# A change to a kernel

A Trainium2 kernel in raw Bass. Each change is traced through the code before it is run; then its result is given, and at the end why.

## The inputs

The reference program's inputs, by name, type and shape:

~~~text
L0_attn_a_hidden_states: float32 [1, 1024, 512]
L0_attn_a_w_qkv: float32 [768, 512]
L0_attn_a_b_qkv: float32 [768]
L0_attn_a_w_dense: float32 [512, 512]
L0_attn_a_b_dense: float32 [512]
L0_attn_b_Wqkv: float32 [512, 384]
L0_attn_b_bqkv: float32 [384]
L0_attn_b_Wo: float32 [128, 512]
L0_attn_b_bo: float32 [512]
L0_ffn_W_up: float32 [512, 512]
L0_ffn_gate_w: float32 [4, 512]
L0_ffn_expert_bias: float32 [4]
L0_ffn_lora_A: float32 [4, 8, 512]
L0_ffn_lora_B: float32 [4, 512, 8]
L1_attn_a_Wq: float32 [512, 4096]
L1_attn_a_bq: float32 [4096]
L1_attn_a_Wk: float32 [512, 1024]
L1_attn_a_bk: float32 [1024]
L1_attn_a_Wv: float32 [512, 1024]
L1_attn_a_bv: float32 [1024]
L1_attn_a_Wo: float32 [4096, 512]
L1_attn_a_bo: float32 [512]
L1_attn_b_w_qkv: float32 [768, 512]
L1_attn_b_b_qkv: float32 [768]
L1_attn_b_w_dense: float32 [512, 512]
L1_attn_b_b_dense: float32 [512]
L1_ffn_gate_w: float32 [16, 512]
L1_ffn_bias: float32 [16]
L1_ffn_Wg: float32 [16, 256, 512]
L1_ffn_Wu: float32 [16, 256, 512]
L1_ffn_Wd: float32 [16, 512, 256]
L1_ffn_Sg: float32 [256, 512]
L1_ffn_Su: float32 [256, 512]
L1_ffn_Sd: float32 [512, 256]
~~~

## The kernel

This version passes the check below. Parts that the changes do not touch are left out, as marked.

~~~python
from collections import Counter
from contextlib import ExitStack, contextmanager
import concourse.bass as bass
from concourse import mybir
ALU = mybir.AluOpType
ACT = mybir.ActivationFunctionType
F32 = mybir.dt.float32
F32R = mybir.dt.float32r
BF16 = mybir.dt.bfloat16
U32 = mybir.dt.uint32
AX_X = mybir.AxisListType.X
P = 128
T = 1024
NT = T // P
H = 512
KC = H // P
HALF = T // 2
BLK = HALF // P
EPS = 1e-5
BIG = 1e30
LOWEST = -3e38
NH, NKV, HD = 32, 8, 16
GH = NH // NKV
QKV = (NH + 2 * NKV) * HD
NQK = NH + NKV
SLOTS = P // HD
D = 128
SCALE = float(D) ** -0.5
NE0, RANK = 4, 8
ZR = NE0 * RANK
NE, INNER, TOPK = 16, 256, 4
# ... lines 32 to 35 left out
def banks_of(qt):
    return qt // BLK + 1
BANKS_BEFORE = [sum(banks_of(q) for q in range(qt)) for qt in range(NT + 1)]
@contextmanager
def stage(nc, name):
    sems = []
    with ExitStack() as scope:
        def sb(n, shape, dt=F32, at=scope):
            return at.enter_context(nc.sbuf_tensor(f"{name}_{n}", shape, dt))
        def sem(n):
            sems.append(nc.alloc_semaphore(f"{name}_{n}"))
            return sems[-1]
# ... lines 48 to 50 left out
class Shared:
    def __init__(self, nc, ctx):
# ... lines 53 to 55 left out
        self.ident, self.ident_b = sb("ident", [P, P]), sb("ident_b", [P, P], BF16)
        self.ones = sb("ones", [P, H])
        self.mask_b = sb("mask_b", [P, P], BF16)
        self.later = sb("later", [P, HALF], BF16)
# ... lines 60 to 63 left out
        self.pair = [ctx.enter_context(nc.psum_tensor(f"pair{i}", [P, 2 * HALF], F32)) for i in range(2)]
# ... lines 65 to 67 left out
class SmallExperts:
    def __init__(self, nc, scope):
# ... lines 70 to 73 left out
        self.loaded, self.b_loaded = nc.alloc_semaphore("lora_loaded"), nc.alloc_semaphore("lora_b_loaded")
        self.filled = nc.alloc_semaphore("lora_filled")
class OneHead:
    def __init__(self, nc, scope, d):
# ... lines 78 to 82 left out
        self.w_loaded, self.loaded = nc.alloc_semaphore("one_w_loaded"), nc.alloc_semaphore("one_loaded")
# ... lines 84 to 90 left out
    def __init__(self, sb, sem, depth=2):
# ... lines 92 to 122 left out
        mm = pe.transpose(g.bank(4 + t % 2)[:, k * P:(k + 1) * P], n.xn[:, t % n.depth, k * P:(k + 1) * P], g.ident[:, :])
    mm.then_inc(n.turned, 1)
def keep_busy(pe, g, bank, n):
    for _ in range(n):
        pe.matmul(g.bank(bank), g.ident_b[:, :], g.later[:, :], start=True, stop=True)
def turned_row(g, t):
    return g.bank(4 + t % 2).rearrange("p (k t) -> p k t", k=KC)
def output_bias(pool, g, n, bd, loaded, count, biased):
    pool.wait_ge(loaded, count)
    for t in range(NT):
        pool.wait_ge(n.row_ready, t + 1)
        pool.tensor_tensor(g.x[:, t, :], g.x[:, t, :], bd[:, :], ALU.add).then_inc(biased, 1)
def constants(nc, g, d):
    with stage(nc, "const") as (sb, sem):
        done = sem("done")
        loaded = [sem(f"loaded{t}") for t in range(NT)]
        with nc.Block() as block:
# ... lines 140 to 149 left out
            def _(pool):
                pool.memset(g.ident[:, :], 0.0).then_inc(done, 1)
                pool.memset(g.mask_b[:, :], 0.0).then_inc(done, 1)
                pool.memset(g.ones[:, :], 1.0).then_inc(done, 1)
                pool.memset(g.later[:, :], 0.0).then_inc(done, 1)
                pool.wait_ge(done, 4)
                pool.affine_select(out=g.ident[:, :], in_=g.ident[:, :], compare_op=ALU.not_equal, fill=1.0,
                                   base=0, pattern=[[-1, P]], channel_multiplier=1).then_inc(done, 1)
                pool.affine_select(out=g.mask_b[:, :], in_=g.mask_b[:, :], compare_op=ALU.is_ge, fill=BIG,
                                   base=0, pattern=[[-1, P]], channel_multiplier=1).then_inc(done, 1)
                pool.affine_select(out=g.later[:, HALF - P:HALF], in_=g.later[:, HALF - P:HALF], compare_op=ALU.is_ge,
                                   fill=BIG, base=0, pattern=[[-1, P]], channel_multiplier=1).then_inc(done, 1)
                pool.wait_ge(done, 7)
                pool.tensor_copy(g.ident_b[:, :], g.ident[:, :]).then_inc(done, 1)
                pool.wait_ge(done, 8)
def fills():
    out = []
    for qt in range(NT):
        for part in range(banks_of(qt)):
            w = min(HALF, (qt + 1) * P - part * HALF)
            n = max(1, min(GH, HALF // w))
            out += [(qt, part, j, n, w) for j in range(0, GH, n)]
    return out
def groups():
    return [(c, kt) for c in range(2) for kt in range(0, BLK * (c + 1), 2)]
FILLS, GROUPS = fills(), groups()
NF, NG = len(FILLS), len(GROUPS)
NF0 = sum(f[0] < BLK for f in FILLS)
NU = NG * GH
GROUPS_BEFORE = (0, sum(c == 0 for c, _ in GROUPS), NG)
def first_query(c, kt):
    return max(0, kt - BLK * c) * P
ORDER16 = (
    "f",
    "s f s f f s f s f f w w f v",
    "s s f f X R X X w X f f s w s f f",
    "s f s f f s f w s T",
    "s w f f s f f s f w s x x f f x r x w",
# ... lines 188 to 216 left out
def projected(rest):
    def tile(t):
        return [("Z", t, k) for k in range(KC)]
    first = [("Y", 0), ("Y", 1), *tile(0), ("Y", 2), *tile(1), ("Y", 3), *tile(2), *tile(3)]
    out = []
    for n, s in enumerate(rest):
        out.append(s)
        if n >= 1 and first:
            out.append(first.pop(0))
    out += first[:2] + [("T", NKV - 1, 1)] + first[2:4]
    out += [("Y", BLK), *first[4:], ("Y", BLK + 1)]
# ... lines 228 to 230 left out
def steps16():
    out = []
    weighed = 0
    for kv in range(NKV):
        count = Counter()
        for token in " ".join(ORDER16).split():
            n = count[token]
            count[token] += 1
            if token == "s":
                out.append(("S", kv, n))
            elif token == "f" and kv + 1 < NKV:
                out.append(("F", kv + 1, n))
            elif token == "r" and kv + 1 < NKV:
                out.append(("R", kv + 1, 0))
            elif token == "x" and kv + 1 < NKV:
# ... lines 246 to 250 left out
            elif token == "w" and (kv or n >= 2):
                out.append(("W", *divmod(weighed // 2, NG), weighed % 2))
# ... lines 253 to 259 left out
    at = out.index(("T", NKV - 1, 0)) + 1
    return out[:at] + projected(out[at:] + [("W", NKV - 1, NG - 1, 0), ("W", NKV - 1, NG - 1, 1)])
STEPS16 = steps16()
BANK16, BEFORE16 = {}, {}
def banks16():
    last = {}
    loop = [s for s in STEPS16 if s[0] in "FRTY" or s[0] == "Z" and s[2] == 0]
    for banks, uses in ((TURN_BANKS[0:2], FIRST_FILLS), (TURN_BANKS, loop)):
        for n, s in enumerate(uses):
# ... lines 269 to 278 left out
class Heads16:
    def __init__(self, sb, sem):
# ... lines 281 to 286 left out
        self.bd = sb("bd", [P, H])
        self.v = sb("v", [P, NT, NKV, HD])
# ... lines 289 to 291 left out
        self.qkT = sb("qkT", [P, NQK, T], BF16)
        self.least = sb("least", [P, 2, NT, GH])
# ... lines 294 to 302 left out
        self.probsT = sb("probsT", [P, 2, GH, 2 * HALF])
# ... lines 304 to 308 left out
        self.tables_loaded, self.out_loaded = sem("tables_loaded"), sem("out_loaded")
        self.qkv_read, self.rope_step, self.split1 = sem("qkv_read"), sem("rope_step"), sem("split1")
        self.rest1_ready, self.rest2_ready, self.stack_ready = sem("rest1_ready"), sem("rest2_ready"), sem("stack_ready")
        self.stackT_ready, self.stackT_copied, self.vg_ready = sem("stackT_ready"), sem("stackT_copied"), sem("vg_ready")
        self.fill_ready, self.fill_read, self.least_ready = sem("fill_ready"), sem("fill_read"), sem("least_ready")
        self.parts_ready, self.seen_ready, self.probs_ready = sem("parts_ready"), sem("seen_ready"), sem("probs_ready")
        self.parts_step, self.most_turned, self.most_copied = sem("parts_step"), sem("most_turned"), sem("most_copied")
        self.slots_ready = sem("slots_ready")
        self.pv_ready, self.ctxT_ready, self.ctx_turned = sem("pv_ready"), sem("ctxT_ready"), sem("ctx_turned")
        self.rsum_ready, self.ctx_ready, self.ctxT2_ready = sem("rsum_ready"), sem("ctx_ready"), sem("ctxT2_ready")
        self.oT_ready, self.out_ready, self.biased = sem("oT_ready"), sem("out_ready"), sem("biased")
        self.added = sem("added")
def attention16(nc, g, d, name, first):
    with stage(nc, name) as (sb, sem):
        ln = Normalisation(sb, sem)
        pad_row, pad_step = sb("pad_row", [P, H]), sem("pad_step")
        a = Heads16(sb, sem)
        with nc.Block() as block:
            @block.sync
            def _(sp):
# ... lines 329 to 332 left out
                sp.dma_start(a.wd[:, :, :], d[name + "_wd"]).then_inc(a.out_loaded, 16)
                sp.dma_start(a.bd[:, :], d[name + "_bd"].partition_broadcast(P)).then_inc(a.out_loaded, 16)
                if first:
# ... lines 336 to 348 left out
            def _(pool):
# ... lines 350 to 355 left out
                def split_most(kv, c):
                    tiles = slice(c * BLK, (c + 1) * BLK)
                    first = 5 * (2 * kv + c)
                    ones = g.ones[:, 0:BLK * GH].rearrange("p (t j) -> p t j", t=BLK)
                    pool.wait_ge(a.least_ready, kv * 2 + c + 1)
                    if kv:
                        pool.wait_ge(a.most_turned, 2 * (kv - 1) + c + 1)
                    pool.tensor_tensor(a.most[:, :, :], a.zero[:, :].rearrange("p (t j) -> p t j", t=BLK),
                                       a.least[:, 0, tiles, :], ALU.subtract).then_inc(a.parts_step, 1)
                    pool.wait_ge(a.parts_step, first + 1)
                    pool.tensor_tensor(a.parts[:, tiles, :, 0], a.most[:, :, :], ones, ALU.mult).then_inc(a.parts_step, 1)
                    pool.wait_ge(a.parts_step, first + 2)
                    pool.tensor_tensor(a.most_rest[:, :, :], a.most[:, :, :], a.parts[:, tiles, :, 0], ALU.subtract)\
                        .then_inc(a.parts_step, 1)
                    pool.wait_ge(a.parts_step, first + 3)
                    pool.tensor_tensor(a.parts[:, tiles, :, 1], a.most_rest[:, :, :], ones, ALU.mult)\
                        .then_inc(a.parts_step, 1)
                    pool.wait_ge(a.parts_step, first + 4)
                    pool.tensor_tensor(a.parts[:, tiles, :, 2], a.most_rest[:, :, :], a.parts[:, tiles, :, 1], ALU.subtract)\
                        .then_inc(a.parts_step, 1)
                    pool.wait_ge(a.parts_step, first + 5)
                    pool.sem_inc(a.parts_ready, 1)
                if first:
                    pool.memset(pad_row[:, :], 0.0).then_inc(pad_step, 1)
                    pool.memset(g.lora.bm[:, :], 0.0).then_inc(g.lora.filled, 1)
                pool.wait_ge(ln.row_ready, NT)
                pool.memset(a.vg[:, :, :, :], 0.0).then_inc(a.vg_ready, 1)
                pool.wait_ge(a.vg_ready, 1)
                pool.memset(a.vg[:, :, :, HD:HD + 1], 1.0).then_inc(a.vg_ready, 1)
                pool.memset(a.stacks[:, :, :, 6:8, :], 0.0).then_inc(a.slots_ready, 1)
                pool.memset(a.parts[:, :, :, :], 0.0).then_inc(a.slots_ready, 1)
                pool.memset(a.zero[:, :], 0.0).then_inc(a.slots_ready, 1)
                pool.wait_ge(a.slots_ready, 3)
                pool.memset(a.stacks[:, :, NH:NQK, 6, 0:3], 1.0).then_inc(a.slots_ready, 1)
                for token, n in opening16("POOL"):
                    if token == "p":
                        second_rest(n)
                    elif token == "s":
                        split_most(0, 0)
                for kv in range(NKV):
                    for c in range(2):
                        if kv or c:
                            split_most(kv, c)
                output_bias(pool, g, ln, a.bd, a.out_loaded, 32, a.biased)
            @block.scalar
            def _(act):
                def row_copy(t):
                    act.wait_ge(ln.turned, t + 1)
                    act.activation(a.xT[:, :, t * P:(t + 1) * P], turned_row(g, t), ACT.Copy).then_inc(a.xT_ready, 1)
                def row_evac(kv, c, j):
                    act.wait_ge(a.most_turned, 2 * kv + c + 1)
                    act.activation(a.qkT[KS:P, kv * GH + j, c * HALF:(c + 1) * HALF],
                                   g.bank(BANK16["R", kv, c])[32 * j:32 * j + 32, :], ACT.Copy).then_inc(a.most_copied, 1)
                def exponentials(kv, n):
                    i, j = divmod(n, GH)
                    c, kt = GROUPS[i]
                    w = sum(HALF - first_query(c, k) for k in (kt, kt + 1))
                    act.wait_ge(a.seen_ready, kv * NU + n + 1)
                    if kv * NG + i >= 2:
                        act.wait_ge(a.pv_ready, 2 * (kv * NG + i - 1))
                    act.activation(a.probsT[:, i % 2, j, 0:w], g.pair[n % 2][:, 0:w], ACT.Exp, scale=-1.0)\
                        .then_inc(a.probs_ready, 1)
# ... lines 418 to 429 left out
                def first_parts(t):
# ... lines 431 to 435 left out
                    act.activation(stack[:, NH:NQK, 1:6:2, :],
                                   rc[:, NH:NQK, :].unsqueeze(2).to_broadcast([P, NKV, 3, HD]), ACT.Copy)\
                        .then_inc(a.split1, 1)
                def stack_copy(m):
                    t, n = divmod(m, 5)
                    act.wait_ge(a.stackT_ready, m + 1)
                    act.activation(a.qkT[:, 8 * n:8 * n + 8, t * P:(t + 1) * P],
# ... lines 443 to 453 left out
                for s in STEPS16:
                    if s[0] == "S":
# ... lines 456 to 463 left out
            def _(pe):
                def qkv(m):
                    t, part = divmod(m, 4)
                    lo, hi, b = ((0, H, 0), (H, QKV, 1))[part // 2]
                    if part == 0:
# ... lines 469 to 472 left out
                    for k in range(KC // 2 * (part % 2), KC // 2 * (part % 2 + 1)):
                        mm = pe.matmul(g.bank(2 * (t % 2) + b)[:, 0:hi - lo], a.xT[:, k, t * P:(t + 1) * P],
                                       a.w[:, k, lo:hi], start=(k == 0), stop=(k == KC - 1))
                    if part % 2:
                        mm.then_inc(a.qkv_ready, 1)
                def turn_stack(m):
                    t, n = divmod(m, 5)
# ... lines 480 to 485 left out
                    for i in range(8):
                        mm = pe.transpose(g.bank(6 + m % 2).bitcast(BF16)[:, i * P:(i + 1) * P],
                                          a.stacks[:, t % 2, 8 * n + i, :, :].rearrange("p s d -> p (s d)"),
                                          g.ident_b[:, :])
# ... lines 490 to 494 left out
                def bank_free(step):
# ... lines 496 to 504 left out
                    elif before:
                        pe.wait_ge(a.added, before[1] + 1)
                def fill(kv, f):
                    qt, part, first, heads, w = FILLS[f]
                    bank_free(("F", kv, f))
                    to = g.bank(BANK16["F", kv, f])
                    for i in range(heads):
                        o, k = i * w, part * HALF
                        masked = part == banks_of(qt) - 1 and heads > 1
                        mm = pe.matmul(to[:, o:o + w], a.qkT[0:KS, kv * GH + first + i, qt * P:(qt + 1) * P],
                                       a.qkT[0:KS, kv + NH, k:k + w], start=True, stop=not masked)
                        if masked:
                            mm = pe.matmul(to[:, o + w - P:o + w], g.ident_b[:, :], g.mask_b[:, :],
                                           start=False, stop=True)
                    mm.then_inc(a.fill_ready, 1)
                def seen(kv, n):
                    i, j = divmod(n, GH)
                    c, pair = GROUPS[i]
                    u = kv * NU + n
                    if u >= 2:
                        pe.wait_ge(a.probs_ready, u - 1)
                    pe.wait_ge(a.most_copied, row_number(kv, c, j) + 1)
                    o = 0
                    for kt in (pair, pair + 1):
                        q = first_query(c, kt)
                        out = g.pair[n % 2][:, o:o + HALF - q]
                        diagonal = kt >= BLK * c
                        mm = pe.matmul(out, a.qkT[:, kv + NH, kt * P:(kt + 1) * P],
                                       a.qkT[:, kv * GH + j, c * HALF + q:(c + 1) * HALF], start=True, stop=not diagonal)
                        if diagonal:
                            mm = pe.matmul(out[:, 0:P], g.mask_b[:, :], g.ident_b[:, :], start=False, stop=True)
                        o += HALF - q
                    mm.then_inc(a.seen_ready, 1)
                def row(kv, c):
                    pe.wait_ge(a.parts_ready, 2 * kv + c + 1)
                    bank_free(("R", kv, c))
                    to = g.bank(BANK16["R", kv, c])
                    for i in range(BLK):
                        mm = pe.matmul(to[:, i * P:(i + 1) * P], a.parts[:, c * BLK + i, :, :].rearrange("p j s -> p (j s)"),
                                       g.ident_b[:, :], start=True, stop=True)
                    mm.then_inc(a.most_turned, 1)
                def weigh(kv, i, half):
                    c, pair = GROUPS[i]
                    pe.wait_ge(a.probs_ready, kv * NU + (i + 1) * GH)
                    if i == 0 and not half:
                        pe.wait_ge(a.vg_ready, kv + 3)
                    if i in GROUPS_BEFORE and not half and 2 * kv + c:
                        pe.wait_ge(a.ctxT_ready, 2 * kv + c)
                    kt = pair + half
                    q = first_query(c, kt)
                    o = half * (HALF - first_query(c, pair))
                    for j in range(GH):
                        mm = pe.matmul(g.bank(6)[32 * j:32 * j + 32, q:HALF], a.vg[:, kv % 2, kt, :],
                                       a.probsT[:, i % 2, j, o:o + HALF - q], start=kt == 0,
                                       stop=kt == BLK * (c + 1) - 1)
# ... lines 560 to 567 left out
                def turn_o(t):
                    pe.wait_ge(a.ctx_ready, 2 * (NKV - 1) + t // BLK + 1)
# ... lines 570 to 574 left out
                def project(t, k):
                    if k == 0:
                        pe.wait_ge(a.out_loaded, 32)
# ... lines 578 to 583 left out
                for token, n in opening16("PE"):
# ... lines 585 to 590 left out
                    elif token == "f":
                        pe.wait_ge(a.xT_ready, NT)
                        pe.wait_ge(a.stackT_copied, 5 * (FILLS[n][0] + 1))
                        fill(0, n)
# ... lines 595 to 598 left out
                for s in STEPS16:
                    if s[0] == "S":
                        seen(s[1], s[2])
                    elif s[0] == "F":
                        fill(s[1], s[2])
# ... lines 604 to 614 left out
            def _(dve):
                ln_stats(dve, g, ln, True)
                def add_query_bias(t):
# ... lines 618 to 621 left out
                    dve.tensor_tensor(a.qks[:, t % 2, 0:NH, :].rearrange("p h d -> p (h d)"), g.bank(2 * (t % 2)),
                                      a.bias[:, 0:H], ALU.add).then_inc(a.qkv_read, 1)
                def add_other_bias(t):
                    b = 2 * (t % 2) + 1
                    dve.wait_ge(a.qkv_ready, 2 * t + 2)
                    dve.tensor_tensor(a.qks[:, t % 2, NH:NQK, :].rearrange("p h d -> p (h d)"), g.bank(b)[:, 0:P],
                                      a.bias[:, H:H + P], ALU.add).then_inc(a.rope_step, 1)
                    dve.tensor_tensor(a.v[:, t, :, :].rearrange("p h d -> p (h d)"), g.bank(b)[:, P:2 * P],
                                      a.bias[:, H + P:QKV], ALU.add).then_inc(a.qkv_read, 1)
                def by_cos_and_sin(t):
# ... lines 632 to 637 left out
                    for n, (lo, hi) in enumerate(((0, NH), (NH, NQK))):
# ... lines 639 to 648 left out
                def rotated(t):
                    rc = a.rcs[:, t % 2, :, :]
                    dve.wait_ge(a.rope_step, 4 * t + 3)
                    dve.tensor_tensor(rc, rc, a.rs[:, :, :], ALU.add).then_inc(a.rope_step, 1)
                def second_parts(t):
# ... lines 654 to 657 left out
                    dve.tensor_copy(stack[:, NH:NQK, 2:5:2, :],
                                    rest1[:, NH:NQK, :].unsqueeze(2).to_broadcast([P, NKV, 2, HD])).then_inc(a.rest2_ready, 1)
# ... lines 660 to 663 left out
                                      ALU.subtract).then_inc(a.stack_ready, 1)
                    dve.tensor_tensor(stack[:, NH:NQK, 0, :], rest1[:, NH:NQK, :], stack[:, NH:NQK, 2, :],
                                      ALU.subtract).then_inc(a.stack_ready, 1)
                def lowest(kv, f):
                    qt, part, first, heads, w = FILLS[f]
                    if kv and f in (0, NF0):
                        dve.wait_ge(a.parts_ready, 2 * (kv - 1) + qt // BLK + 1)
                    dve.wait_ge(a.fill_ready, kv * NF + f + 1)
                    held = g.bank(BANK16["F", kv, f])
                    if part == banks_of(qt) - 1 and heads == 1:
                        mm = dve.tensor_tensor_reduce(out=held[:, 0:w], in0=held[:, 0:w], in1=g.later[:, HALF - w:HALF],
                                                      scale=1.0, scalar=BIG, op0=ALU.add, op1=ALU.min,
                                                      accum_out=a.least[:, part, qt, first:first + 1])
                    else:
                        mm = dve.tensor_reduce(a.least[:, part, qt, first:first + heads],
                                               held[:, 0:heads * w].rearrange("p (j k) -> p j k", j=heads), AX_X, ALU.min)
                    mm.then_inc(a.fill_read, 1)
                    if f == NF0 - 1:
                        dve.wait_ge(a.fill_read, kv * NF + f + 1)
                        dve.sem_inc(a.least_ready, 1)
                    if f == NF - 1:
                        dve.wait_ge(a.fill_read, kv * NF + f + 1)
                        dve.tensor_tensor(a.least[:, 0, BLK:NT, :], a.least[:, 0, BLK:NT, :], a.least[:, 1, BLK:NT, :],
                                          ALU.min).then_inc(a.least_ready, 1)
                def normalise(kv, c):
# ... lines 689 to 694 left out
                    for t in range(BLK):
                        o = a.ctx[:, c * BLK + t, :].rearrange("p (g d) -> p g d", g=NKV)[:, kv, :]
# ... lines 697 to 699 left out
                def add(t):
                    dve.wait_ge(a.out_ready, t + 1)
                    dve.wait_ge(a.biased, t + 1)
                    dve.tensor_tensor(g.x[:, t, :], g.bank(BANK16["Z", t, 0]), g.x[:, t, :], ALU.add).then_inc(a.added, 1)
                    dve.wait_ge(a.added, t + 1)
# ... lines 705 to 728 left out
                for s in STEPS16:
# ... lines 730 to 735 left out
                    elif s[0] == "Z" and s[2] == KC - 1:
                        add(s[1])
def lora_ffn(nc, g, d, name, next_loads=None):
    with stage(nc, name) as (sb, sem):
        ln = Normalisation(sb, sem)
# ... lines 741 to 755 left out
        z_turned, zT_ready, out_ready, added = sem("z_turned"), sem("zT_ready"), sem("out_ready"), sem("added")
        with nc.Block() as block:
# ... lines 758 to 790 left out
            def _(pe):
# ... lines 792 to 794 left out
                for t in range(NT + 2):
# ... lines 796 to 799 left out
                    if t < NT:
# ... lines 801 to 807 left out
                        if t >= 3:
                            pe.wait_ge(added, t - 2)
# ... lines 810 to 827 left out
            def _(dve):
# ... lines 829 to 835 left out
                for t in range(NT + 2):
                    if t + 2 < NT:
                        ln_row(dve, g, ln, t + 2)
                    if t < NT:
                        gz = g.bank(6 + t % 2)
                        dve.wait_ge(gz_ready, t + 1)
                        dve.tensor_tensor(logits[:, t, 0:NE0], gz[:, 0:NE0], ebias[:, :], ALU.add).then_inc(pick_step, 1)
# ... lines 843 to 854 left out
                    if t >= 2:
                        dve.wait_ge(out_ready, t - 1)
                        dve.tensor_tensor(g.x[:, t - 2, :], g.bank((t - 2) % 3), g.x[:, t - 2, :], ALU.add)\
                            .then_inc(added, 1)
                        dve.wait_ge(added, t - 1)
                        dve.bn_stats(g.stats[:, t - 2, :], g.x[:, t - 2, :])
def single_head(nc, g, d, name):
    with stage(nc, name) as (sb, sem):
        ln = Normalisation(sb, sem)
# ... lines 864 to 871 left out
        probs, probsT = sb("probs", [P, 2, T]), sb("probsT", [P, 2, NT, P])
        least, rsum, rinv = sb("least", [P, NT]), sb("rsum", [P, NT]), sb("rinv", [P, NT])
        ctxT = sb("ctxT", [P, 2, P])
        xT_ready, bias_ready, biased = sem("xT_ready"), sem("bias_ready"), sem("biased")
# ... lines 876 to 878 left out
        scores_ready, least_ready, probs_ready = sem("scores_ready"), sem("least_ready"), sem("probs_ready")
        turned, evac_dve, evac_act = sem("probs_turned"), sem("evac_dve"), sem("evac_act")
        pv_ready, ctxT_ready = sem("pv_ready"), sem("ctxT_ready")
        out_ready, rinv_ready, added = sem("out_ready"), sem("rinv_ready"), sem("added")
        with nc.Block() as block:
            @block.gpsimd
            def _(pool):
# ... lines 886 to 892 left out
                output_bias(pool, g, ln, bo, loaded, 64, biased)
            @block.scalar
            def _(act):
# ... lines 896 to 900 left out
                for h in range(2):
                    s = slice(h * HALF, (h + 1) * HALF)
                    act.wait_ge(qk_ready, 2 * h + 1)
                    act.activation(qT[:, s], g.bank(2 * h), ACT.Identity, bias=bqs[:, 0:1], scale=-SCALE)\
# ... lines 905 to 912 left out
                def exps(qt):
# ... lines 914 to 916 left out
                    act.activation(probs[:, qt % 2, :], g.pair[qt % 2][:, :], ACT.Exp, bias=least[:, qt:qt + 1],
                                   scale=-1.0, accum_out=rsum[:, qt:qt + 1]).then_inc(probs_ready, 1)
                exps(0)
                for qt in range(NT):
# ... lines 921 to 925 left out
                    act.activation(probsT[:, qt % 2, BLK:NT, :], g.bank(5).rearrange("p (k q) -> p k q", k=BLK),
# ... lines 927 to 931 left out
            def _(pe):
# ... lines 933 to 951 left out
                def scores(qt):
                    pe.wait_ge(qk_split, 4)
                    if qt >= 2:
                        pe.wait_ge(probs_ready, qt - 1)
# ... lines 956 to 959 left out
                def weigh(qt):
# ... lines 961 to 965 left out
                    for kt in range(NT):
                        mm = pe.matmul(g.bank(6)[:, 0:P], v[:, kt, :], probsT[:, qt % 2, kt, :],
                                       start=(kt == 0), stop=(kt == NT - 1))
                    mm.then_inc(pv_ready, 1)
                def project(qt):
# ... lines 971 to 973 left out
                    if qt >= 1:
                        pe.wait_ge(added, qt)
# ... lines 976 to 978 left out
                for qt in range(NT):
                    if qt + 2 < NT:
                        scores(qt + 2)
                    pe.wait_ge(probs_ready, qt + 1)
                    for b in range(2):
                        if qt >= 1:
                            pe.wait_ge((evac_dve, evac_act)[b], qt)
                        for i in range(BLK):
                            kt = BLK * b + i
                            mm = pe.transpose(g.bank(4 + b)[:, i * P:(i + 1) * P], probs[:, qt % 2, kt * P:(kt + 1) * P],
# ... lines 989 to 998 left out
            def _(dve):
# ... lines 1000 to 1004 left out
                for t in range(NT):
                    dve.wait_ge(v_ready, t + 1)
                    dve.tensor_tensor(v[:, t, :], g.bank(6 + t % 2)[:, 0:D], bv[:, :], ALU.add).then_inc(v_copied, 1)
                def low(qt):
                    dve.wait_ge(scores_ready, qt + 1)
                    dve.tensor_reduce(least[:, qt:qt + 1], g.pair[qt % 2][:, :], AX_X, ALU.min).then_inc(least_ready, 1)
                def add(qt):
                    dve.wait_ge(probs_ready, qt + 1)
# ... lines 1013 to 1015 left out
                    dve.wait_ge(biased, qt + 1)
                    dve.scalar_tensor_tensor(out=g.x[:, qt, :], in0=g.bank(7), scalar=rinv[:, qt:qt + 1],
                                             in1=g.x[:, qt, :], op0=ALU.mult, op1=ALU.add).then_inc(added, 1)
                    dve.wait_ge(added, qt + 1)
# ... lines 1020 to 1022 left out
                for qt in range(NT):
# ... lines 1024 to 1028 left out
                    dve.tensor_copy(probsT[:, qt % 2, 0:BLK, :], g.bank(4).rearrange("p (k q) -> p k q", k=BLK))\
                        .then_inc(evac_dve, 1)
                    if qt >= 2:
                        add(qt - 2)
                add(NT - 2)
                add(NT - 1)
# ... lines 1035 to 1048 left out
HEADS128 = NKV * GH
# ... lines 1050 to 1089 left out
def steps(engine):
    turns, count = [], Counter()
    bounds = {"w": NKV * (2 + 2 * GH), "x": NT}
# ... lines 1093 to 1095 left out
    for h, text in rows + [(HEADS128, text) for text in SCHEDULE[engine][0]]:
        for token in text.split():
# ... lines 1098 to 1108 left out
            elif h < HEADS128 and not (before and h == 0) or before and h == HEADS128:
                of = {"Q": of + 1, "K": of // GH + 1}.get(kind, max(of, 0) // GH)
                if of < (HEADS128 if kind == "Q" else NKV):
# ... lines 1112 to 1114 left out
def ordinal(turns, *kinds):
    return {s: n + 1 for n, s in enumerate(s for s in turns if s[0] in kinds)}
PRODUCTS = ("Q", "K", "V", "v", "O", "W")
IN_BANK = ordinal(PE_STEPS, *PRODUCTS)
BANK_ORDER = list(IN_BANK)
# ... lines 1120 to 1139 left out
SPLIT_NO = {piece: n + 1 for n, piece in enumerate(PIECE_ORDER)}
# ... lines 1141 to 1151 left out
def banks_until(u):
    h, qt = divmod(u, NT)
    return h * BANKS_BEFORE[NT] + BANKS_BEFORE[qt]
def attention128(nc, g, d, name):
    with stage(nc, name) as (sb, sem):
        ln = Normalisation(sb, sem)
# ... lines 1158 to 1161 left out
        bias = sb("bias", [P, 2 + GH, NKV])
# ... lines 1163 to 1172 left out
        least = sb("least", [P, 4])
        later = ln.xn[:, 0, :].bitcast(BF16)
        rsum, rinv = sb("rsum", [P, 2, NT]), sb("rinv", [P, 2, NT])
        later_step = sem("later_step")
        loaded, biased, scaled = sem("loaded"), sem("biased"), sem("scaled")
# ... lines 1178 to 1184 left out
        scores_ready, least_ready, probs_ready = sem("scores_ready"), sem("least_ready"), sem("probs_ready")
        turned, p_high, p_split = sem("probs_turned"), sem("p_high"), sem("p_split")
        c_high, c_split, rinv_ready, added = sem("c_high"), sem("c_split"), sem("rinv_ready"), sem("added")
# ... lines 1188 to 1191 left out
        def p_tile(tiles, u, i):
            h, qt = divmod(u, NT)
# ... lines 1194 to 1200 left out
        with nc.Block() as block:
            @block.sync
            def _(sp):
                sp.dma_start(bias[:, :, :], d["L1a_bias"]).then_inc(loaded, 16)
                for n, piece in enumerate(PIECE_ORDER):
# ... lines 1206 to 1213 left out
            def _(pool):
                for s in POOL_STEPS:
                    if s == ("w", RAW_SLOTS + 1):
                        pool.wait_ge(ln.turned, NT)
                        pool.memset(later, 0.0).then_inc(later_step, 1)
                        pool.wait_ge(later_step, 1)
                        pool.affine_select(out=later[:, T - P:T], in_=later[:, T - P:T], compare_op=ALU.is_ge, fill=BIG,
                                           base=0, pattern=[[-1, P]], channel_multiplier=1).then_inc(later_step, 1)
# ... lines 1222 to 1231 left out
                    elif s[0] == "x":
# ... lines 1233 to 1235 left out
                        pool.tensor_tensor(g.x[:, s[1], :], g.x[:, s[1], :], bo[:, :], ALU.add).then_inc(biased, 1)
# ... lines 1237 to 1249 left out
            def _(act):
# ... lines 1251 to 1254 left out
                for s in ACT_STEPS:
                    if s[0] == "e":
                        u = s[1]
                        h, qt = divmod(u, NT)
# ... lines 1259 to 1262 left out
                        act.activation(probs[:, u % 2, 0:n], g.pair[u % 2][:, keys_at(qt):keys_at(qt) + n], ACT.Exp, bias=least[:, u % 4:u % 4 + 1],
                                       scale=-1.0, accum_out=rsum[:, h % 2, qt:qt + 1]).then_inc(probs_ready, 1)
                    elif s[0] == "p":
                        u = s[1]
                        h, qt = divmod(u, NT)
                        for i in range(banks_of(qt)):
# ... lines 1269 to 1291 left out
                    else:
                        kind, of, half = s
                        r = rope_slot(kind, of, half)
                        own, f = (0, 1.0) if kind == "K" else (2 + of % GH, -SCALE)
# ... lines 1296 to 1300 left out
                        act.activation(lin[:, r, :], aux_bank(s), ACT.Identity, bias=bias[:, own, kv:kv + 1], scale=f)
                        for o in (0, P // 2):
                            q = P // 2 - o
                            mm = act.activation(swapped[o:o + P // 2, r, :], aux_bank(s)[q:q + P // 2, :], ACT.Identity,
                                                bias=bias[q:q + P // 2, own, kv:kv + 1], scale=f)
                        mm.then_inc(lin_ready, 1)
            @block.tensor
            def _(pe):
                def bank_free(s):
# ... lines 1310 to 1312 left out
                    held = BANK_ORDER[n]
                    if held[0] == "O":
                        pe.wait_ge(added, ADDED["o", held[1], held[2]])
                    elif held[0] == "W":
                        pe.wait_ge(c_split, C_SPLIT["c", held[1], held[2]])
                    elif held[0] == "v":
                        pe.wait_ge(v_split, V_SPLIT[held])
                    elif held[0] == "V":
                        pe.wait_ge(v_moved, V_MOVED[held])
                    else:
                        pe.wait_ge(lin_ready, LIN[held])
                for s in PE_STEPS:
# ... lines 1325 to 1330 left out
                    elif s[0] == "s":
# ... lines 1332 to 1336 left out
                        if u >= 2:
                            pe.wait_ge(probs_ready, u - 1)
# ... lines 1339 to 1345 left out
                    elif s[0] == "t":
                        u = s[1]
                        pe.wait_ge(probs_ready, u + 1)
                        for i in range(banks_of(u % NT)):
# ... lines 1350 to 1352 left out
                            for k in range(min(BLK, u % NT + 1 - BLK * i)):
                                kt = BLK * i + k
# ... lines 1355 to 1388 left out
            def _(dve):
# ... lines 1390 to 1400 left out
                for s in DVE_STEPS:
                    if s[0] == "m":
# ... lines 1403 to 1405 left out
                        held = g.pair[u % 2][:, at:at + n]
                        dve.wait_ge(later_step, 2)
                        dve.wait_ge(scores_ready, u + 1)
                        dve.tensor_tensor_reduce(out=held, in0=held, in1=later[:, T - n:T], scale=1.0, scalar=BIG, op0=ALU.add,
                                                 op1=ALU.min, accum_out=least[:, u % 4:u % 4 + 1]).then_inc(least_ready, 1)
# ... lines 1411 to 1416 left out
                    elif s[0] == "c":
                        _, h, c = s
                        tiles = slice(c * BLK, (c + 1) * BLK)
                        dve.wait_ge(probs_ready, h * NT + BLK * (c + 1))
# ... lines 1421 to 1424 left out
                    elif s[0] == "o":
                        _, h, t = s
                        if h == 0:
                            dve.wait_ge(biased, t + 1)
                        dve.wait_ge(rinv_ready, C_SPLIT["c", h, t // BLK])
                        dve.wait_ge(aux_ready, AUX["O", h, t])
                        dve.scalar_tensor_tensor(out=g.x[:, t, :], in0=aux_bank(("O", h, t)), scalar=rinv[:, h % 2, t:t + 1],
                                                 in1=g.x[:, t, :], op0=ALU.mult, op1=ALU.add).then_inc(added, 1)
                        if h == HEADS128 - 1:
                            dve.wait_ge(added, ADDED[s])
# ... lines 1435 to 1446 left out
                    else:
# ... lines 1448 to 1451 left out
                        dve.tensor_tensor(lin[:, r, :], lin[:, r, :], swapped[:, r, :], ALU.add).then_inc(summed, 1)
# ... lines 1453 to 1461 left out
LATE = 2
# ... lines 1463 to 1468 left out
def routed_ffn(nc, g, d, name, sums_dram, out=None):
    with stage(nc, name) as (sb, sem), ExitStack() as before_blocks:
        def early(n, shape, dt=F32):
            return sb(n, shape, dt, before_blocks)
        ln = Normalisation(sb, sem, NT)
# ... lines 1474 to 1483 left out
        with ExitStack() as in_store:
            sb("first_spent", [P, 2, GU, H], at=in_store)
            token_no = sb("token_no", [P, T], at=in_store)
            own = sb("own", [P, LATE, T], F32R, in_store)
# ... lines 1488 to 1505 left out
        hit, part = early("hit", [P, NT, TOPK, NE]), early("part", [P, NT, TOPK, NE])
# ... lines 1507 to 1536 left out
        out_ready, added, kept = sem("out_ready"), sem("added"), sem("kept")
# ... lines 1538 to 1550 left out
        with nc.Block() as block:
            @block.sync
            def _(sp):
# ... lines 1554 to 1578 left out
                for t in range(NT):
                    sp.wait_ge(added, t + 1)
# ... lines 1581 to 1601 left out
            def _(pool):
# ... lines 1603 to 1617 left out
                pool.iota(facts[:, :, 1].rearrange("p (t k) -> p t k", k=TOPK), [[1, NT], [0, TOPK]], base=0,
                          channel_multiplier=0, allow_small_or_imprecise_dtypes=True).then_inc(constants, 1)
                pool.wait_ge(filled, 3)
                pool.affine_select(out=before_b[:, :], in_=before_b[:, :], compare_op=ALU.is_gt, fill=0.0,
                                   base=0, pattern=[[1, P]], channel_multiplier=-1).then_inc(constants, 1)
                pool.affine_select(out=earlier[:, :, :], in_=earlier[:, :, :], compare_op=ALU.is_gt, fill=0.0,
                                   base=0, pattern=[[1, NE], [-1, NE]], channel_multiplier=0).then_inc(constants, 1)
# ... lines 1625 to 1637 left out
                for b in range(NB - LATE):
# ... lines 1639 to 1647 left out
                    pool.indirect_dma_start(
                        out=sums_dram[b % 2],
                        out_offset=bass.IndirectOffsetOnAxis(ap=token[:, b:b + 1], axis=0),
                        in_=y[:, b % YRING, :], in_offset=None, compute_op=ALU.add).then_inc(summed[b % 2], 16)
# ... lines 1652 to 1704 left out
            def _(pe):
# ... lines 1706 to 1752 left out
                def shared_down(t):
# ... lines 1754 to 1758 left out
                    if t >= 3:
                        pe.wait_ge(added, t - 2)
# ... lines 1761 to 1778 left out
                def turn_block(b):
# ... lines 1780 to 1782 left out
                    else:
                        pe.wait_ge(added, NT)
# ... lines 1785 to 1788 left out
                def gate_up(b):
# ... lines 1790 to 1792 left out
                    for k in range(KC):
                        if k % 2 == 0:
                            pe.wait_ge(w_split, 2 * b + 3 + k // 2)
                        out, first, final = g.bank(b % 2), k == 0, k == KC - 1
# ... lines 1797 to 1854 left out
            def _(dve):
# ... lines 1856 to 1882 left out
                def add_shared(t):
                    dve.wait_ge(out_ready, t + 1)
                    dve.tensor_tensor(g.x[:, t, :], g.bank(4 + t % 3), g.x[:, t, :], ALU.add).then_inc(added, 1)
# ... lines 1886 to 1973 left out
                dve.tensor_tensor(weight[:, :], weight[:, :], told[:, 4, :], ALU.add).then_inc(weight_ready, 1)
# ... lines 1975 to 2024 left out
                for t in range(NT):
                    dve.wait_ge(back_loaded[t], 16)
                    dve.wait_ge(late_ready, t + 1)
                    dve.tensor_tensor(g.x[:, t, :], g.bank(LATE_BANKS[t % 4]), g.x[:, t, :], ALU.add).then_inc(back, 1)
# ... lines 2029 to 2047 left out
def layouts(i):
# ... lines 2049 to 2066 left out
    scale = np.float32(-1.0 / HD)
# ... lines 2068 to 2123 left out
~~~

## The check

Each version is built for the chip and then run in the instruction-level simulator with its race detector on. The run must end, and the outputs must be finite and agree with the reference within bounds. A version can fail by a data race, a semaphore race, a deadlock, NaN or inf, wrong values, a read of memory that it has not written, or a refusal by the build. The simulator fills memory that was never written with NaN and refuses most reads of bytes that still belong to an earlier tile. The race detector takes semaphore waits and drains, with what follows from them, as order. Queue order serves between TensorE's matmuls and transposes, except in the row-tile case below; on another engine it does not order a compute instruction's write after an earlier compute instruction's read, whatever the distance. It also counts as data races, when nothing orders them, two engines on one PSUM bank and 32-partition quadrant, reads included; two matmuls from different row tiles of one tiling mode into one bank and quadrant; and two Pool instructions in which different Q7 cores both read or both write the same 16 partitions, the cores being counted from each operand's start partition. A wait on an engine's compute instruction covers its earlier compute instructions. Most reads of SBUF or PSUM bytes last written under another tensor's name are refused, padding included.

## Change 1, to the kernel above

~~~diff
--- before.py
+++ after.py
@@ -177,6 +177,10 @@
 NF0 = sum(f[0] < BLK for f in FILLS)
 NU = NG * GH
 GROUPS_BEFORE = (0, sum(c == 0 for c, _ in GROUPS), NG)
+def on_diagonal(i):
+    c, kt = GROUPS[i]
+    return kt >= BLK * c
+CLEARED = {u: n + 1 for n, u in enumerate(u for u in range(NKV * NU) if on_diagonal(u % NU // GH))}
 def first_query(c, kt):
     return max(0, kt - BLK * c) * P
 ORDER16 = (
@@ -317,7 +321,7 @@
         self.pv_ready, self.ctxT_ready, self.ctx_turned = sem("pv_ready"), sem("ctxT_ready"), sem("ctx_turned")
         self.rsum_ready, self.ctx_ready, self.ctxT2_ready = sem("rsum_ready"), sem("ctx_ready"), sem("ctxT2_ready")
         self.oT_ready, self.out_ready, self.biased = sem("oT_ready"), sem("out_ready"), sem("biased")
-        self.added = sem("added")
+        self.added, self.cleared = sem("added"), sem("cleared")
 def attention16(nc, g, d, name, first):
     with stage(nc, name) as (sb, sem):
         ln = Normalisation(sb, sem)
@@ -375,6 +379,18 @@
                         .then_inc(a.parts_step, 1)
                     pool.wait_ge(a.parts_step, first + 5)
                     pool.sem_inc(a.parts_ready, 1)
+                def clear(kv, n):
+                    i, j = divmod(n, GH)
+                    c, kt = GROUPS[i]
+                    w = HALF - first_query(c, kt)
+                    pool.wait_ge(a.probs_ready, kv * NU + n + 1)
+                    blocks = a.probsT[:, i % 2, j, 0:2 * w].rearrange("p (n w) -> p n w", n=2)[:, :, 0:P]
+                    pool.affine_select(out=blocks, in_=blocks, compare_op=ALU.is_ge, fill=0.0, base=0,
+                                       pattern=[[0, 2], [1, P]], channel_multiplier=-1).then_inc(a.cleared, 1)
+                def add_output_bias(t):
+                    if t == 0:
+                        pool.wait_ge(a.out_loaded, 32)
+                    pool.tensor_tensor(g.x[:, t, :], g.x[:, t, :], a.bd[:, :], ALU.add).then_inc(a.biased, 1)
                 if first:
                     pool.memset(pad_row[:, :], 0.0).then_inc(pad_step, 1)
                     pool.memset(g.lora.bm[:, :], 0.0).then_inc(g.lora.filled, 1)
@@ -392,11 +408,17 @@
                         second_rest(n)
                     elif token == "s":
                         split_most(0, 0)
-                for kv in range(NKV):
-                    for c in range(2):
-                        if kv or c:
-                            split_most(kv, c)
-                output_bias(pool, g, ln, a.bd, a.out_loaded, 32, a.biased)
+                for s in STEPS16:
+                    if s[0] == "S":
+                        kv, n = s[1], s[2]
+                        if n == 0:
+                            split_most(kv, 1)
+                        elif n == NU // 3 and kv + 1 < NKV:
+                            split_most(kv + 1, 0)
+                        elif n == NU // 3 + 1:
+                            add_output_bias(kv)
+                        if on_diagonal(n // GH):
+                            clear(kv, n)
             @block.scalar
             def _(act):
                 def row_copy(t):
@@ -528,11 +550,8 @@
                     for kt in (pair, pair + 1):
                         q = first_query(c, kt)
                         out = g.pair[n % 2][:, o:o + HALF - q]
-                        diagonal = kt >= BLK * c
                         mm = pe.matmul(out, a.qkT[:, kv + NH, kt * P:(kt + 1) * P],
-                                       a.qkT[:, kv * GH + j, c * HALF + q:(c + 1) * HALF], start=True, stop=not diagonal)
-                        if diagonal:
-                            mm = pe.matmul(out[:, 0:P], g.mask_b[:, :], g.ident_b[:, :], start=False, stop=True)
+                                       a.qkT[:, kv * GH + j, c * HALF + q:(c + 1) * HALF], start=True, stop=True)
                         o += HALF - q
                     mm.then_inc(a.seen_ready, 1)
                 def row(kv, c):
@@ -546,6 +565,8 @@
                 def weigh(kv, i, half):
                     c, pair = GROUPS[i]
                     pe.wait_ge(a.probs_ready, kv * NU + (i + 1) * GH)
+                    if on_diagonal(i):
+                        pe.wait_ge(a.cleared, CLEARED[kv * NU + (i + 1) * GH - 1])
                     if i == 0 and not half:
                         pe.wait_ge(a.vg_ready, kv + 3)
                     if i in GROUPS_BEFORE and not half and 2 * kv + c:
~~~

### Trace

1. Hunks in order.
 - `on_diagonal` and `CLEARED`: host-side tables over 192 units.
 - `Heads16`: new semaphore `cleared`.
 - Pool: new `clear` (in-place `affine_select` on `a.probsT`) and `add_output_bias` (`g.x`, `a.bd`, `biased`).
 - Pool loop: walks `STEPS16` and places `split_most`, bias and clears; the `output_bias` call goes.
 - `seen`: the `mask_b` matmul goes, and every score matmul has `stop=True`.
 - `weigh`: new wait on `cleared`.

2. Tables. BLK is 4, so `GROUPS` = (0,0),(0,2),(1,0),(1,2),(1,4),(1,6), giving NG = 6, GH = 4, NU = 24. `on_diagonal` holds for i = 0, 1, 4, 5, which is 16 units per kv. `CLEARED[0]` = 1, `CLEARED[7]` = 8, `CLEARED[16]` = 9, `CLEARED[23]` = 16, `CLEARED[24]` = 17, and the last is 128. The old test `kt >= BLK * c` picked the same tiles, both of each pair.

3. Does `clear` reach the right columns? In `seen`, the second tile begins at `HALF - q` of the first. For i = 0 or 4, q is 0 and then 128, so the tiles are 0:512 and 512:896. `w` = 512, and the view of 0:1024 split in two and cut to 0:P gives 0:128 and 512:640. For i = 1 or 5, q is 256 and then 384, so the tiles are 0:256 and 256:384. `w` = 256 gives 0:128 and 256:384. Each is the diagonal block. All selected bytes lie within the 0:896 or 0:384 that the exponential wrote, so no unwritten byte is read.

4. Is the triangle the right way round? `probsT` has keys on partitions and queries in columns. The select keeps where query − partition >= 0. The removed matmul computed `mask_b.T`, and `mask_b` keeps 0 where partition − column >= 0 and has BIG elsewhere, so the transpose has BIG where key > query. Both remove the same elements, and the zero step in `[0, 2]` restarts the triangle for the second block.

5. Do the sums still see zeros? The row sum comes from the ones column `a.vg[:, :, :, HD:HD + 1]` through the weigh matmul, not from an `accum_out` of the Exp. It therefore follows the clear. The least value still comes from masked fills, so a future key can give an exponential above 1. It would have to beat the query's own least by about 88 to overflow fp32. The host line `scale = np.float32(-1.0 / HD)` suggests small scores, and the select replaces those elements by 0.0 anyway. No finite error follows for the kept elements.

6. PSUM after the mask matmul is gone. For i = 1 the two score matmuls share one bank, both with `start=True`. As the Trainium skill's PSUM page says, the second clears bits but not data, and nothing later accumulates there. `seen_ready` rides on the last matmul, and MATMULs complete in program order.

7. Read after write on `probsT`. `clear(kv, n)` waits `probs_ready >= kv * NU + n + 1`; unit 0 waits 1, unit 40 (kv 1, n 16) waits 41, unit 191 waits 192. `weigh(0, 0)` waits `cleared >= CLEARED[3]` = 4; `weigh(1, 4)` waits `CLEARED[43]` = 16 + 12 = 28; `weigh(7, 5)` waits 128. Only Pool increments `cleared`, in order, so a wait covers the earlier clears. The wait stands for either half.

8. Could ACT rewrite a slot while Pool still clears it? `exponentials` for global group G waits `pv_ready >= 2 * (G - 1)`, both halves of G − 2, the last user of slot i % 2. Those matmuls sit behind PE's `cleared` wait, so ACT's write follows the clear transitively. Concurrent exponentials of other j touch other bytes. Each clear starts at partition 0 over 128 partitions for both operands, so no Q7 core touches another's partitions. Lines 560 to 567, with the `pv_ready` increment, are left out; the unchanged ACT wait depended on it already.

9. Order of `split_most`. The opening gives (0,0). Then n = 0 gives (kv,1) and n = 8 gives (kv+1,0): (0,1),(1,0),(1,1),...,(7,0),(7,1). That is the old order, so `first = 5 * (2 * kv + c)` and the `parts_ready` counts agree. At kv = 7, n = 8 neither branch fires.

10. Can Pool, now slower, close a cycle? `split_most(kv, 1)` sits behind `clear(kv-1, 23)`. That needs the exponential of unit 23, which needs `seen(kv-1, 23)` and the weighing of group 3, both of the earlier round on PE. The split also needs `least_ready` 2kv + 2, from fills issued in the earlier round or the opening, and `most_turned` 2kv, R of the earlier round. Its consumers are R(kv,1), in the third row after six s tokens, and `lowest(kv+1, 11)`, the twelfth f; both come after S(kv,0).

11. The next split, (kv+1,0), sits behind `clear(kv, 7)` and waits `least_ready` 2kv + 3, so it needs fills 0 to 10 (NF0 = 1+2+4+4 = 11). The third row reaches the eleventh f. A w stands before it. For kv = 0 this is the third w, `weigh(0, 0, 0)`, which needs clears 0 to 3. Those stand before that split on Pool and behind only `split_most(0, 1)`. For kv >= 1 the first two w tokens weigh group 5 of kv − 1, needing `clear(kv-1, 23)`, which precedes `split_most(kv, 1)` on Pool. Weighing group 4 needs clears 16 to 19 behind the (kv+1,0) split, whose fills precede it on PE. Of the splits, `lowest(kv+1, 0..10)` waits directly only for split (kv,0). No cycle appears in the printed rows; part of `ORDER16` and of the step builder is left out.

12. Bias. `add_output_bias(kv)` fires at n = 9 for kv = 0..7, hence t = 0..7, eight increments as before. The per-row wait is gone, but Pool has already passed `pool.wait_ge(ln.row_ready, NT)`, which covers every row. `out_loaded` 32 is waited once, at t = 0, covering the `a.wd` and `a.bd` loads. DVE's `add(t)` waits `biased >= t + 1`, and the projection begins after T(7,0); bias 7 at S(7,9) depends on no addition. So neither order nor count breaks.

13. Legality. `probsT` is F32 in SBUF, which Pool may access. The pattern has two free dimensions matching a [P, 2, P] view, the form `earlier[:, :, :]` uses, with in-place operands as in `constants`. `cleared` is one more semaphore, allocated through the stage. `output_bias` remains in use by `single_head`.

14. Weighing up. The riskiest new access is Pool's in-place write of `probsT` between ACT's write and PE's read. `pe.wait_ge(a.cleared, CLEARED[...])` closes it on one side, and `pv_ready` closes the reuse side. What risk remains lies in the unseen part of the step order, where a stall could hide, and in an extreme score overflow. The forecast is a pass.

Verdict before the run: it passes the check (chance of passing: 88 in 100).

### Result

The version produced NaN or inf.

~~~text
NonfiniteError: dt.float32@pair0_set:[[1024, 128], [1, 896]]_acted has 2 nonfinite elements, 0.001743861607142857%
~~~

## Trying a fix

Step 5 met this overflow and wrongly let it go. The message puts 2 nonfinite values among the 128 × 896 that an activation makes from `pair0`. In `exponentials` only i = 0 and i = 4 have w = 512 + 384 = 896. `least` comes from masked fills, so it bounds kept keys only. Once `seen` lost the `mask_b` matmul, a future key can lie more than about 88 below `least`, and `ACT.Exp` with `scale=-1.0` gives inf before `clear` runs. The repair must bound the Exp's input on diagonal units. A kept value is a negated score minus its row's least, so at least 0 up to rounding: a Relu in place leaves it nearly unchanged and caps every exponential at 1. A constant shift would bound nothing; the mask matmul would undo the change.

~~~diff
--- before.py
+++ after.py
@@ -322,5 +322,5 @@
         self.rsum_ready, self.ctx_ready, self.ctxT2_ready = sem("rsum_ready"), sem("ctx_ready"), sem("ctxT2_ready")
         self.oT_ready, self.out_ready, self.biased = sem("oT_ready"), sem("out_ready"), sem("biased")
-        self.added, self.cleared = sem("added"), sem("cleared")
+        self.added, self.cleared, self.floored = sem("added"), sem("cleared"), sem("floored")
 def attention16(nc, g, d, name, first):
     with stage(nc, name) as (sb, sem):
@@ -436,5 +436,9 @@
                     if kv * NG + i >= 2:
                         act.wait_ge(a.pv_ready, 2 * (kv * NG + i - 1))
-                    act.activation(a.probsT[:, i % 2, j, 0:w], g.pair[n % 2][:, 0:w], ACT.Exp, scale=-1.0)\
+                    held = g.pair[n % 2][:, 0:w]
+                    if on_diagonal(i):
+                        act.activation(held, held, ACT.Relu).then_inc(a.floored, 1)
+                        act.wait_ge(a.floored, CLEARED[kv * NU + n])
+                    act.activation(a.probsT[:, i % 2, j, 0:w], held, ACT.Exp, scale=-1.0)\
                         .then_inc(a.probs_ready, 1)
                 def output_copy(t):
~~~

Every diagonal exponential is now at most 1, so none overflows. The wait on `floored` orders Relu's write before the Exp's read; its counts run to 128 like `CLEARED`. `seen_ready` orders the Relu after the matmuls, and `probs_ready` keeps the next matmuls behind the Exp. New risks are one more semaphore, the order of units in the left-out ACT loop, and a stall in unseen steps that the NaN hid. A pass is likely. Chance of passing: 85 in 100.

The patched version passed the check.

The run confirms that bounding the Exp's input removes the nonfinite values; it was not run on a chip. The patch cures the fault and keeps the change: the mask matmul stays out and `clear` still zeroes future keys. It adds one ACT pass and one wait per diagonal unit, and its Relu covers all `w` columns although only two blocks of `P` need it.

## Why change 1 failed

The check refuses a nonfinite value when an activation produces it, even if a later instruction overwrites it. An Exp must therefore be bounded for every element it reads, masked ones included. Before the change the `mask_b` matmul in `seen` did that by adding `BIG`.

On a chip `weigh` waits for `cleared`, so if `affine_select` truly replaces inf by `fill=0.0`, the output is unharmed; no run shows it.

The trace in hindsight. Step 5 went wrong. It found the right place, "a future key can give an exponential above 1", and the right threshold of about 88. It then closed the matter on `scale = np.float32(-1.0 / HD)` and on "the select replaces those elements by 0.0 anyway". The scale line bounds no score, and `pool.wait_ge(a.probs_ready, kv * NU + n + 1)` puts the select after the ACT write. The actual score values are not printed, so the hazard could be seen but not its certainty.

Step 14 names "an extreme score overflow" yet ranks it below a pass. Steps 2, 3 and 11 hold on recount: `CLEARED` up to 128, the column ranges and the 11 early fills. The patched version kept the clears and their waits and passed.

To carry over. When a mask moves from before an exponential to after it, check that something, such as the subtracted extreme or a clamp, still bounds the elements to be masked. If the extreme is taken over the kept scores only and nothing else caps the input, the exponential can overflow before the later clear reaches it.
